# A change to a kernel

A Trainium2 kernel in raw Bass for eight cores. Each change is traced through the code before it is run; then its result is given, and at the end why.

## The inputs

The reference program's inputs, by name, type and shape, before any split over the cores:

~~~text
x: float32 [8, 512, 512]
condB_theta: float32 [8]
condB_phi: float32 [8]
itok_B_34_63: int32 [8]
fside_Bx16xSxS_0: float32 [8, 16, 512, 512]
itok_B_0_15: int32 [8]
condB_dt: float32 [8]
mask_Bx1xSxS_bk0: bool [8, 1, 512, 512]
L1_cond_W_ada: float32 [512, 1024]
L1_cond_b_ada: float32 [1024]
L1_cond_Wq: float32 [512, 512]
L1_cond_bq: float32 [512]
L1_cond_Wk: float32 [512, 512]
L1_cond_bk: float32 [512]
L1_cond_Wv: float32 [512, 512]
L1_cond_bv: float32 [512]
L1_cond_Wo: float32 [512, 512]
L1_cond_bo: float32 [512]
L1_cond_W1: float32 [512, 2048]
L1_cond_b1: float32 [2048]
L1_cond_W2: float32 [2048, 512]
L1_cond_b2: float32 [512]
L1_cond_g2: float32 [512]
L1_cond_beta2: float32 [512]
L2_cond_down_W: float32 [128, 512]
L2_cond_down_b: float32 [128]
L2_cond_up_W: float32 [512, 128]
L2_cond_up_b: float32 [512]
L2_cond_expert_W: float32 [16, 128, 128]
L2_cond_expert_b: float32 [16, 128]
L2_cond_domain_emb: float32 [16, 128]
L2_cond_ln_gamma: float32 [512]
L2_cond_ln_beta: float32 [512]
L3_cond_A_grid: float32 [2, 512, 512]
L3_cond_B_grid: float32 [3, 512, 512]
~~~

## The kernel

This version passes the check below. Parts that the changes do not touch are left out, as marked.

~~~python
import math
from contextlib import ExitStack
import concourse.bass as bass
import concourse.mybir as mybir
from concourse.alu_op_type import AluOpType as ALU
ACT = mybir.ActivationFunctionType
F32 = mybir.dt.float32
F32R = mybir.dt.float32r
BF16 = mybir.dt.bfloat16
I32 = mybir.dt.int32
U8 = mybir.dt.uint8
P = 128
S = 512
D = 512
T = S // P
DT = D // P
HEADS = 16
DH = D // HEADS
GH = P // DH
GROUPS = HEADS // GH
STEPS = GROUPS * T
UNITS = STEPS * GH
FF = 2048
FT = FF // P
QUARTERS = 4
FQ = FT // QUARTERS
ADP = 128
EXPERTS = 16
MASKED = -1.0e30
EPS = 1e-5
HALF = D // 2
HT = HALF // P
TWO_PI_A = 6.28125
TWO_PI_B = 0.00193500518798828125
TWO_PI_C = 2 * math.pi - TWO_PI_A - TWO_PI_B
ROUND = 1.5 * 2.0 ** 23
PI_IN = 3.1415925
COL_B1, COL_BQ = 0, FT
COL_BK = COL_BQ + GROUPS
COL_DOWN_B = COL_BK + GROUPS
COL_FREQ = COL_DOWN_B + 1
COL_EXPERT_B = COL_FREQ + HT
COL_DOMAIN_E = COL_EXPERT_B + EXPERTS
COL_EDGE = COL_DOMAIN_E + EXPERTS
COL_SCALARS = COL_EDGE + 6
COL_INTS = COL_SCALARS + 3
COLUMNS = COL_INTS + 2
ROW_BV, ROW_BO, ROW_G2, ROW_BETA2 = range(4)
ROW_UP_B, ROW_GAMMA, ROW_BETA = range(3)
SCALAR_THETA, SCALAR_PHI, SCALAR_DT = range(3)
PAD = 2
EDGE_OWN, EDGE_OTHER = [3.5, -4.5, 2.5, -0.5], [0.5, -1.5, 1.5, -0.5]
LAST = T - 1
# ... lines 54 to 60 stand in the diff
OUTPUT_GROUPS = [range(GROUPS // 2), range(GROUPS // 2, GROUPS - 1), range(GROUPS - 1, GROUPS)]
EARLY_STAGES = len(OUTPUT_GROUPS) - 1
JOB_OA = JOB_QK + 2 * (GROUPS - 2)
JOB_O = range(JOB_OA + EARLY_STAGES * T, JOB_OA + (EARLY_STAGES + 1) * T)
JOB_H = range(JOB_O[-1] + 1, JOB_O[-1] + 1 + T)
SLOTS = 5
RING = SLOTS * GH
SCORE_BANKS = 3
TURN, TAKE, CONTEXT, TAKE_CTX = 3, 3, 9, 11
DVE_HEADS = (1,)
UNSTACKED = 2 * GH
def slot_v(t):
    return 1 + t
def slot_project(g, which):
    if g == 1:
        return range(which - 1, which)
    first = g * T * GH - 23 + 7 * which
    return range(first, first + 4)
def slot_taken(g, which):
    return slot_project(g, which)[-1] + 1
def slot_oa(stage, j):
    if stage == 0:
        return slot_taken(GROUPS - 1, 1) + 1 + (len(OUTPUT_GROUPS[0]) + 1) * j + j // 3
    return (OUTPUT_GROUPS[stage][-1] + 1) * T * GH + 2 + GH * j
def slot_o(j):
    return UNITS + (0, GH, GH + 2, GH + 3)[j]
W1_ON_POOL = (0, QUARTERS - 1)
W1_AT, W1_LOADED = (14, 30, 43, 53), (8, 11, 14)
W1_FIRST_REST = 23
ON_POOL = range(3, UNITS, 2)
def job_q(g):
    return JOB_QK + 2 * (g - 2) if g >= 2 else JOB_Q0 + 2 * g
def job_k(g):
    return job_q(g) + 1
def by_rows(array):
    return array.rearrange("(p t) d -> p t d", t=T)
def identity(nc, pool, padded, ident, zeroed):
    nc.gpsimd.memset(padded[:, :], 0.0).then_inc(zeroed, 1)
    pool.wait_ge(zeroed, 1)
    return nc.gpsimd.affine_select(out=ident[:, :], in_=ident[:, :], compare_op=ALU.not_equal, fill=1.0,
                                   base=0, pattern=[[-1, P]], channel_multiplier=1)
HI_LO = ((0, 0), (0, 1), (1, 0))
def three(hi_lo_left, hi_lo_right):
    return [(hi_lo_left[i], hi_lo_right[j]) for i, j in HI_LO]
class Shared:
    def __init__(self, nc, ctx):
        def sb(name, shape, dt=F32):
            return ctx.enter_context(nc.sbuf_tensor(name, shape, dt))
        def sem(name):
            return ctx.enter_context(nc.semaphore(name))
        self.padded = sb("padded", [P, P + 2 * PAD])
        self.ident = self.padded[:, PAD:PAD + P]
        self.weights = sb("weights", [P, QUARTERS, 2 * DT * D], F32R)
        self.x1 = sb("x1", [P, T, D])
        self.raw = sb("raw", [P, DT, D])
        self.columns = sb("columns", [P, COLUMNS])
        self.ints = self.columns[:, COL_INTS:COL_INTS + 2].bitcast(I32)
        self.scalars = self.columns[:, COL_SCALARS:COL_SCALARS + 3]
        self.power, self.eps = sb("power", [P, 1]), sb("eps", [P, 1])
        self.stats, self.moments, self.rstd = sb("stats", [P, T, 6]), sb("moments", [P, T, 2]), sb("rstd", [P, T])
        self.w1_in, self.w1_rounded, self.w1_split = sem("w1_in"), sem("w1_rounded"), sem("w1_split")
        self.w2_in = [sem(f"w2_in{i}") for i in range(2)]
        self.ident_made = sem("ident_made")
        self.experts, self.ids = sb("experts", [P, EXPERTS, ADP]), sb("ids", [P, EXPERTS])
        self.expert_in = sem("expert_in")
        self.banks = [ctx.enter_context(nc.psum_tensor(f"shared{i}", [P, 512], F32)) for i in range(SCORE_BANKS)]
    def slot(self, n, part, tiles=DT):
        size = DT * D
# ... lines 129 to 135 stand in the diff
            return at.enter_context(nc.sbuf_tensor("at_" + name, shape, dt))
        def sem(name):
            return ctx.enter_context(nc.semaphore("at_" + name))
        def bank(name):
            return ctx.enter_context(nc.psum_tensor("at_" + name, [P, 512], F32))
        ident, x1, raw = shared.ident, shared.x1, shared.raw
        stats, moments, rstd = shared.stats, shared.moments, shared.rstd
        wv, wq, wk, xt = ([shared.slot(n, part) for part in range(2)] for n in (SLOT_V, SLOT_QW, SLOT_KW, SLOT_X))
        bq_raw, bk = (shared.columns[:, c:c + GROUPS] for c in (COL_BQ, COL_BK))
        KR = 3 * DH
        with ExitStack() as early:
            w_ada = sb("w_ada", [P, DT, 2 * D], at=early)
            mask_in = sb("mask_in", [P, T, S], U8, at=early)
            ada_row = sb("ada_row", [1, 2 * D], at=early)
            ones = sb("ones", [1, P], at=early)
            sb("beside_stacks", [P, 3 * DT * S - DT * 2 * D - T * S // 4 - 2 * D - P], at=early)
            rot = sb("rot", [P, 2, 2, T, P], at=early)
            unshifted = rot[:, :, :, :, :].rearrange("p a b t n -> p (a b t n)").rearrange("p (t n) -> p t n", t=DT)
            diagonal = unshifted[:, 0:2, :].rearrange("p c (t n) -> p c t n", t=DT)
        with ExitStack() as late:
            sb("under_h", [P, 2 * DT * S], at=late)
        stacks = [[sb(f"{n}_stack{i}", [KR, GH, S], F32R) for n in "qk"] for i in range(2)]
        q_stack, k_stack = [s[0] for s in stacks], [s[1] for s in stacks]
        rows = sb("rows", [P, 4, D])
        bv, bo, g2, beta2 = (rows[:, n, :] for n in (ROW_BV, ROW_BO, ROW_G2, ROW_BETA2))
        wo = sb("wo", [P, DT, D])
        masked_add, ident_bf = sb("masked_add", [P, T, S], BF16), sb("ident_bf", [P, P], BF16)
        bq = sb("bq", [P, GROUPS])
        cond_cols = sb("cond_cols", [P, 2 * DT])
        angle, turns, waves = (sb(n, [P, 2, 4]) for n in ("angle", "turns", "waves"))
        unused = sb("unused", [P, 1])
        step_x, silu = sb("step_x", [P, 2]), sb("silu", [P, DT])
        v_sb = sb("v_sb", [P, T, D])
        later_q, later_k = ([sb(f"{n}_{part}", [P, S], F32R)[:, :] for part in ("hi", "lo")] for n in "qk")
        with ExitStack() as early:
            first_q, first_k = ([sb(f"first_{n}_{part}", [P, S], F32R, at=early)[:, :] for part in ("hi", "lo")] for n in "qk")
        ctx_t = sb("ctx_t", [P, GROUPS, S])
        def q_parts(g):
            return later_q if g else first_q
        def k_parts(g):
            return later_k if g else first_k
        probs = sb("probs", [P, RING, S])
        normed, divisors = [probs[:, j, :] for j in range(T)], [probs[:, T + j, 0:P] for j in range(T)]
        probs_t = [sb(f"probs_t{i}", [P, GH, T, P]) for i in range(2)]
        neg_max, sums, spoilt, recip = ([sb(f"{n}{i}", [P, GH]) for i in range(2)]
                                        for n in ("neg_max", "sums", "spoilt", "recip"))
        recip_b = [sb(f"recip_b{i}", [P, P]) for i in range(2)]
        raw_v, raw_k = (p[:, :, :, :].rearrange("p a b c -> p a (b c)") for p in probs_t)
        raw_q = ctx_t[:, :, :]
        ps_s = shared.banks
        ps_p = [bank(f"ps_p{i}") for i in range(2)]
        ps_x = [bank(f"ps_x{i}") for i in range(2)]
        ps_ctx, ps_recip = ([bank[:, n * P:(n + 1) * P] for bank in ps_x] for n in range(2))
        ps_m = bank("ps_m")
        scale_row, shift_row = ps_p
        trig_in, row_in, rows_in, wo_in = sem("trig_in"), sem("row_in"), sem("rows_in"), sem("wo_in")
        norm_rows_in = sem("norm_rows_in")
        ada_in = [sem(f"ada_in{i}") for i in range(DT)]
        raw_in = [sem(f"raw_in{i}") for i in range(3)]
        x_in, mask_landed = [sem(f"x_in{i}") for i in range(2)], sem("mask_landed")
        bias_landed = [sem(f"bias_landed{i}") for i in range(SLOTS)]
        zeroed, consts, chain, waved = sem("zeroed"), sem("consts"), sem("chain"), sem("waved")
        ones_made, cond_made, cond_chain, cond_taken = sem("ones_made"), sem("cond_made"), sem("cond_chain"), sem("cond_taken")
# ... lines 199 to 243 left out
        def rest_w1(engine, ops, q, tiles=range(DT)):
# ... lines 245 to 258 left out
        with nc.Block() as block:
            @block.sync
            def _(sp):
# ... lines 262 to 300 left out
            def _(pool):
# ... lines 302 to 336 left out
            def _(dve):
# ... lines 338 to 346 left out
                then(v.tensor_scalar(step_x[:, 1:2], step_x[:, 0:1], 40.0, None, ALU.mult))
                for c in range(2):
                    v.tensor_scalar(angle[:, c, 0:HT], shared.columns[:, COL_FREQ:COL_FREQ + HT], step_x[:, 1:2], None,
                                    ALU.mult).then_inc(chain, 1)
# ... lines 351 to 353 left out
                for c in range(2):
                    then(v.tensor_scalar(turns[:, c, :], angle[:, c, :], 1 / (2 * math.pi), 0.25 * c, ALU.mult, ALU.add))
                then(v.tensor_scalar(turns[:, :, :], turns[:, :, :], ROUND, None, ALU.add))
                then(v.tensor_scalar(turns[:, :, :], turns[:, :, :], ROUND, None, ALU.subtract))
                for part in (TWO_PI_A, TWO_PI_B, TWO_PI_C):
                    then(v.scalar_tensor_tensor(angle[:, :, :], turns[:, :, :], -part, angle[:, :, :], ALU.mult, ALU.add))
                then(v.tensor_scalar(angle[:, 1, :], angle[:, 1, :], math.pi / 2, None, ALU.add))
                v.tensor_scalar(angle[:, :, :], angle[:, :, :], PI_IN, -PI_IN, ALU.min, ALU.max).then_inc(waved, 1)
                then(v.tensor_scalar(bq[:, :], bq_raw, DH ** -0.5, None, ALU.mult))
# ... lines 363 to 366 left out
                def rotate(i):
                    half = slice(i * HX, (i + 1) * HX)
                    for c in range(2):
# ... lines 370 to 372 left out
                        v.scalar_tensor_tensor(first, first, cos, rot[:, 0, c, half, :], ALU.mult, ALU.add).then_inc(rotated, 1)
                        v.scalar_tensor_tensor(second, second, cos, rot[:, 1, c, half, :], ALU.mult, ALU.subtract).then_inc(rotated, 1)
# ... lines 375 to 380 left out
                def standardise(i):
                    for t in range(i * HX, (i + 1) * HX):
                        dve.wait_ge(rstd_made, t + 1)
                        v.tensor_scalar(x1[:, t, :], x1[:, t, :], moments[:, t, 0:1], rstd[:, t:t + 1],
                                        ALU.subtract, ALU.mult).then_inc(x_ready, 1)
# ... lines 386 to 391 left out
                def take_columns():
                    dve.wait_ge(cond_made, 1)
                    for c, row in enumerate((scale_row, shift_row)):
                        v.tensor_tensor(diagonal[:, c, :, :], row[:, :].rearrange("p (n t) -> p t n", t=DT),
                                        ident[:, :].rearrange("p (o n) -> p o n", o=1).to_broadcast([P, DT, P]), ALU.mult).then_inc(cond_chain, 1)
# ... lines 397 to 403 left out
                def scale_residual(t):
                    if t == 0:
                        dve.wait_ge(job_taken, JOB_X + DT)
                    v.tensor_tensor(in_order(unshifted[:, t, :]), x1[:, t, :].rearrange("p (c f) -> p f c", c=4),
                                    in_order(scale_row[:, :]), ALU.mult).then_inc(residual_chain, 1)
# ... lines 409 to 424 left out
                for t in range(DT):
                    dve.wait_ge(rounded, t + 1)
                    v.scalar_tensor_tensor(unshifted[:, t, :], job_bank(JOB_X + t)[:, :], cond_cols[:, t:t + 1],
                                           xt[0][:, t, :].bitcast(F32), ALU.mult, ALU.subtract).then_inc(unshifted_made, 1)
# ... lines 429 to 431 left out
                v.scalar_tensor_tensor(wq[1], raw_q, DH ** -0.5, wq[0].bitcast(F32), ALU.mult, ALU.subtract).then_inc(queries_split, 1)
# ... lines 433 to 458 left out
                def spoil(s):
                    dve.wait_ge(scores_biased, GH * (s + 1))
                    v.tensor_scalar(spoilt[s % 2][:, :], neg_max[s % 2][:, :], 1.0e10, 0.0, ALU.mult, ALU.mult).then_inc(recip_made, 1)
# ... lines 462 to 469 left out
                def take_ctx(s):
                    g, t = s // T, s % T
                    dve.wait_ge(recip_copied, s + 1)
                    v.tensor_tensor(ctx_t[:, g, t * P:(t + 1) * P], ps_ctx[s % 2], recip_b[s % 2][:, :],
                                    ALU.mult).then_inc(ctx_taken, 1)
# ... lines 475 to 496 left out
                def scale_normal(j):
# ... lines 498 to 501 left out
                    v.scalar_tensor_tensor(normed[j], x1[:, j, :], moments[:, j, 0:1], g2,
                                           ALU.subtract, ALU.mult).then_inc(hid_scaled, 1)
# ... lines 504 to 548 left out
                new_x1(LAST)
                scale_normal(LAST)
# ... lines 551 to 553 left out
            def _(act):
# ... lines 555 to 651 left out
                round_job(JOB_H[LAST], h[0][:, :, LAST * P:])
            @block.tensor
            def _(pe):
# ... lines 655 to 671 left out
                def project(which, g, first=0, last=None):
                    w, cols = (wq, wk)[which], slice(g * P, (g + 1) * P)
                    job((job_q, job_k)[which](g), [(w[i][:, t, cols], xt[j][:, t, :]) for i, j in HI_LO for t in range(DT)],
                        first, last)
                def values(t):
                    cols = slice(t * P, (t + 1) * P)
                    job(JOB_V + t, [(xt[i][:, k, cols], wv[j][:, k, :]) for i, j in HI_LO for k in range(DT)])
# ... lines 679 to 762 left out
                def keep_warm(count):
                    for _ in range(count):
                        nc.tensor.matmul(ps_ctx[0], ident[:, :], ident[:, :], start=True, stop=True)
                pe.wait_ge(shared.ident_made, 3)
                keep_warm(WARM_UP[0])
# ... lines 768 to 773 left out
                keep_warm(WARM_UP[1])
                pe.wait_ge(waved, 3)
                for t in range(DT):
                    pe.wait_ge(ada_in[t], 16)
                    made = cond_rows(silu[:, t:t + 1].to_broadcast([P, P]), w_ada[:, t, :], stop=t == LAST)
                made.then_inc(cond_made, 1)
                for j in range(T):
                    keep_warm(WARM_UP[2 + j])
# ... lines 782 to 786 left out
                keep_warm(WARM_UP[-1])
# ... lines 788 to 798 left out
                for t in range(-1, slot_o(LAST) + 1):
# ... lines 800 to 820 left out
                    for j in range(T):
                        if t == slot_o(j):
                            if j == LAST:
# ... lines 824 to 843 left out
def feed_forward(nc, a, shared, h, out_dram):
    with ExitStack() as ctx:
        def sb(name, shape, dt=F32, at=ctx):
            return at.enter_context(nc.sbuf_tensor("ff_" + name, shape, dt))
# ... lines 848 to 859 left out
        with ExitStack() as late:
            cols, neighbours = sb("cols", [P, 2, W], at=late), sb("neighbours", [P, D], at=late)
            x2t, mix_grid, q = sb("x2t", [P, DT, P], at=late), sb("mix_grid", [P, D], at=late), sb("q", [P, W], at=late)
        sb("under_acts", [P, 2 * S + FQ * D + D])
        by_col = sb("by_col", [P, T, 2, D])
# ... lines 865 to 895 left out
        y_scaled, f_made, f_copied = sem("y_scaled"), sem("f_made"), sem("f_copied")
        grid_in = [sem(f"grid_in{i}") for i in range(4)]
        grid_chain, grids_made, mix_in, centred = sem("grid_chain"), sem("grids_made"), sem("mix_in"), sem("centred")
        row_chain, rows_made, cols_made, edge_chain = sem("row_chain"), sem("rows_made"), sem("cols_made"), sem("edge_chain")
# ... lines 900 to 902 left out
        cols_read, mid_filled = sem("cols_read"), sem("mid_filled")
        slope_diagonals_made, neighbour_chain = sem("slope_diagonals_made"), sem("neighbour_chain")
        out_ready, stored, w2_last_split = sem("out_ready"), sem("stored"), sem("w2_last_split")
        ADAPTER = 2
        ROW_STEPS = 6
        CENTRES = (1, 2, 3, 5)
        def up(t):
            return by_row[:, t, 0, :]
        def dn(t):
            return by_row[:, t, 1, :]
        with nc.Block() as block:
            @block.sync
            def _(sp):
                def load_w2(n, out):
                    sp.dma_start(out[:, :, :], a["L1_cond_W2"][n * D:(n + 1) * D].rearrange("(t p) n -> p t n", p=P)).then_inc(shared.w2_in[n % 2], 16)
                load_w2(1, raw2)
                sp.dma_start(b2[:, :], a["L1_cond_b2"].partition_broadcast(P)).then_inc(b2_in, 16)
                sp.dma_start(down_t[:, :, :], a["down_t"].rearrange("(t p) n -> p t n", p=P)).then_inc(adapter_in, 16)
                sp.dma_start(up_t[:, :], a["up_t"]).then_inc(adapter_in, 16)
                sp.dma_start(rows[:, :, :], a["adapter_rows"].partition_broadcast(P)).then_inc(rows_in, 16)
                sp.dma_start(edges[:, :, :].rearrange("p a b -> p (a b)"), a["edge_weights"].partition_broadcast(P)).then_inc(consts, 16)
                for edge in range(2):
                    sp.dma_start(edge_weights[edge * LOWER:edge * LOWER + EDGE_ROWS, :], a["edge_rows"][edge]).then_inc(consts, 16)
                sp.dma_start(by_col[:, :, 1, :], by_rows(a["L3_cond_B_grid"][1])).then_inc(grid_in[3], 16)
                sp.dma_start(by_col[:, :, 0, :], by_rows(a["L3_cond_A_grid"][1])).then_inc(grid_in[2], 16)
                sp.wait_ge(w2_split, 2)
                load_w2(2, raw)
                sp.wait_ge(w2_split, 4)
                load_w2(3, raw2)
                def load_mix(n):
                    sp.dma_start(mix_grid[:, :], by_rows(a["L3_cond_B_grid"][2])[:, ORDER[n], :]).then_inc(mix_in, 16)
                sp.wait_ge(ff_filled, FT)
                sp.dma_start(by_row[:, :, 0, :], by_rows(a["L3_cond_A_grid"][0])).then_inc(grid_in[0], 16)
                sp.dma_start(by_row[:, :, 1, :], by_rows(a["L3_cond_B_grid"][0])).then_inc(grid_in[1], 16)
                sp.wait_ge(act_split, FT)
                sp.wait_ge(w2_last_split, 2)
                sp.wait_ge(x1_biased, 1)
                load_mix(0)
                def load_edge(n, edge, row):
                    first = edge * LOWER + 2 * n
                    sp.dma_start(edge_rows[first:first + 2, :], by_row[row:row + 1, ORDER[n], :, :]).then_inc(edge_in, 16)
                for n in range(LAST):
                    sp.wait_ge(rows_made, 2 * n + 2)
                    load_mix(n + 1)
                    load_edge(n, 0, 0)
                    load_edge(n, 1, P - 1)
                for n, t in enumerate(ENDS):
                    sp.wait_ge(out_ready, n + 1)
                    sp.dma_start(by_rows(out_dram)[:, t, :], x1[:, t, :]).then_inc(stored, 16)
                sp.wait_ge(stored, 16 * T)
            @block.gpsimd
            def _(pool):
                g_ = nc.gpsimd
                pool.wait_ge(rows_in, 16)
                for n, t in enumerate(ORDER):
                    pool.wait_ge(turned, n + 1)
                    g_.tensor_tensor(x1[:, t, :], x1[:, t, :], up_b, ALU.add).then_inc(x2_biased, 1)
                    if n == LAST:
                        pool.wait_ge(rows_made, 2 * LAST)
                        g_.tensor_tensor(neighbours[:, :], dn(t - 1), up(t + 1), ALU.add).then_inc(neighbours_made, 1)
                    pool.wait_ge(stats_made, 2 * n + 2)
                    g_.tensor_tensor(rstd[:, t:t + 1], moments[:, t, 1:2], shared.eps[:, :], ALU.add).then_inc(rstd_chain, 1)
                    pool.wait_ge(rstd_chain, n + 1)
# ... lines 966 to 976 stand in the diff
                pool.wait_ge(centre_made, CENTRES[LAST] - 1)
                pool.wait_ge(neighbours_made, 1)
                g_.tensor_tensor(centre[:, t, :], centre[:, t, :], neighbours[:, :], ALU.add).then_inc(centre_made, 1)
            @block.vector
            def _(dve):
                v = nc.vector
                done = [0]
                def then(ins):
                    ins.then_inc(pick_chain, 1)
                    done[0] += 1
                    dve.wait_ge(pick_chain, done[0])
                def prepare_experts():
                    then(v.tensor_copy(dom_in[:, :], shared.ints[:, 1:2]))
                    then(v.tensor_scalar(dom[:, :], dom_in[:, :], 0.0, float(EXPERTS - 1), ALU.max, ALU.min))
                    then(v.tensor_tensor(valid[:, :], dom[:, :], dom_in[:, :], ALU.is_equal))
                    dve.wait_ge(shared.expert_in, 32)
                    then(v.tensor_scalar(pick_e[:, :], ids[:, :], dom[:, 0:1], None, ALU.is_equal))
                    then(v.tensor_scalar(pick_b[:, :], pick_e[:, :], valid[:, 0:1], None, ALU.mult))
                    then(v.tensor_scalar(unpicked[:, :], valid[:, :], -1.0, 1.0, ALU.mult, ALU.add))
                    then(v.tensor_tensor(shifts[:, 0, :], columns[:, COL_EXPERT_B:COL_EXPERT_B + EXPERTS], pick_b[:, :], ALU.mult))
                    then(v.tensor_tensor(shifts[:, 1, :], columns[:, COL_DOMAIN_E:COL_DOMAIN_E + EXPERTS], pick_e[:, :], ALU.mult))
                    then(v.tensor_reduce(shift[:, :], shifts[:, :, :], mybir.AxisListType.XY, ALU.add))
                    for out, factor in ((half_dt, 0.5), (quarter_dt, 0.25), (minus_half_dt, -0.5)):
                        then(v.tensor_scalar(out[:, :], shared.scalars[:, SCALAR_DT:SCALAR_DT + 1], factor, None, ALU.mult))
                    then(v.tensor_scalar(expert[0][:, :], ident[:, :], unpicked[:, 0:1], None, ALU.mult))
                def add_expert(e):
                    then(v.scalar_tensor_tensor(expert[(e + 1) % 2][:, :], experts[:, e, :], pick_b[:, e:e + 1],
                                                expert[e % 2][:, :], ALU.mult, ALU.add))
                def rest_w2(n, half, split):
                    dve.wait_ge(w2_rounded, n + 1)
                    tiles = slice(half * FQ // 2, (half + 1) * FQ // 2)
                    v.tensor_tensor(shared.slot(n, 1)[:, tiles], (raw, raw2)[n % 2][:, tiles, :], shared.slot(n, 0)[:, tiles].bitcast(F32),
                                    ALU.subtract).then_inc(split, 1)
                def upwards(grids, landed):
                    for n in landed:
                        dve.wait_ge(grid_in[n], 16)
                    v.tensor_tensor(grids[:, :, 0, :], grids[:, :, 1, :], grids[:, :, 0, :], ALU.subtract).then_inc(grid_chain, 1)
                def downwards(grids, before):
                    dve.wait_ge(grid_chain, before)
                    v.scalar_tensor_tensor(grids[:, :, 1, :], grids[:, :, 1, :], 2.0, grids[:, :, 0, :],
                                           ALU.mult, ALU.subtract).then_inc(grid_chain, 1)
                for i in range(FT):
                    dve.wait_ge(gelu_made, 2 * i + 2)
                    v.tensor_tensor(acts[1][:, i, :], act32[:, i % 2, :], acts[0][:, i, :].bitcast(F32), ALU.subtract).then_inc(act_split, 1)
                    if i == 0:
                        prepare_experts()
                    if i == 2:
                        dve.wait_ge(b2_in, 16)
                        v.tensor_tensor(x1[:, :, :], x1[:, :, :], b2[:, :].unsqueeze(1).to_broadcast([P, T, D]), ALU.add).then_inc(x1_biased, 1)
                    if i % FQ in (1, 2) and i > FQ:
                        rest_w2(i // FQ - 1, i % FQ - 1, w2_split)
                    if i in EXPERTS_AT:
                        first = EXPERTS_AT.index(i) * FQ
                        for e in range(first, first + FQ):
                            add_expert(e)
                    if i == EXPERTS_AT[-1]:
                        v.sem_inc(expert_made, 1)
                        for n, diagonal in enumerate(diagonals):
                            v.tensor_scalar(diagonal, ident[:, :], columns[:, COL_EDGE + n:COL_EDGE + n + 1], None,
                                            ALU.mult).then_inc(diagonals_made, 1)
                        v.tensor_scalar(half_diagonal[:, :], ident[:, :], half_dt[:, 0:1], None, ALU.mult).then_inc(diagonals_made, 1)
                    if i == 11:
                        upwards(by_col, (2, 3))
                    if i == 12:
                        downwards(by_col, 1)
                for half in range(2):
                    rest_w2(QUARTERS - 1, half, w2_last_split)
                def add(out, first, second):
                    return v.tensor_tensor(out, first, second, ALU.add)
                def grids_sum():
                    dve.wait_ge(w2_split, 2 * (QUARTERS - 1))
                    dve.wait_ge(grid_chain, 3)
                    v.scalar_tensor_tensor(centre[:, :, :], by_row[:, :, 1, :], 2.0, by_col[:, :, 0, :], ALU.mult, ALU.add).then_inc(grids_made, 1)
                    dve.wait_ge(grids_made, 1)
                    add(centre[:, :, :], centre[:, :, :], by_col[:, :, 1, :]).then_inc(grids_made, 1)
                def new_x2(n):
                    t = ORDER[n]
                    dve.wait_ge(acc_filled, n + 1)
                    if n == 0:
                        dve.wait_ge(x1_biased, 1)
                    add(x1[:, t, :], acc[n % 2][:, :], x1[:, t, :]).then_inc(x2_made, 1)
                def field(n):
                    t = ORDER[n]
                    f = x1[:, t, :]
                    dve.wait_ge(up_done, n + 1)
                    dve.wait_ge(x2_biased, n + 1)
                    add(f, ps_u[:, :], f).then_inc(y_made, 1)
                    dve.wait_ge(y_made, n + 1)
                    v.bn_stats(stats[:, t, :], f).then_inc(stats_made, 1)
                    dve.wait_ge(stats_made, 2 * n + 1)
                    v.bn_aggr(moments[:, t, :], stats[:, t, :]).then_inc(stats_made, 1)
                    dve.wait_ge(stats_made, 2 * n + 2)
                    v.scalar_tensor_tensor(f, f, moments[:, t, 0:1], gamma, ALU.subtract, ALU.mult).then_inc(y_scaled, 1)
                def end_field(n):
                    t = ORDER[n]
                    f = x1[:, t, :]
                    dve.wait_ge(rstd_made, n + 1)
                    dve.wait_ge(y_scaled, n + 1)
                    v.scalar_tensor_tensor(ps_u[:, :], f, rstd[:, t:t + 1], beta, ALU.mult, ALU.add).then_inc(f_made, 1)
# ... lines 1076 to 1086 stand in the diff
                    v.scalar_tensor_tensor(q[:, 0:W:D + 1], q[:, 0:W:D + 1], 3.0, q[:, 3:D - 1:D - 5], ALU.mult, ALU.add).then_inc(row_chain, 1)
                    dve.wait_ge(row_chain, before + 5)
                    v.tensor_tensor(last_slope if n == LAST else slope[:, :], q[:, 2:W], q[:, 0:D], ALU.subtract).then_inc(row_chain, 1)
                    if n == LAST:
                        return
                    dve.wait_ge(row_chain, before + 6)
                    v.scalar_tensor_tensor(dn(t), slope[:, :], -1.0, dn(t), ALU.mult, ALU.add).then_inc(rows_made, 1)
                    add(up(t), slope[:, :], up(t)).then_inc(rows_made, 1)
                def edge_columns(n):
                    dve.wait_ge(cols_made, 2 * n + 2)
                    for c, (out, first) in enumerate(((0, 1), (D + 1, D + 1 - T))):
                        v.tensor_tensor(col_p[:, c, :, :], cols[:, :, first:first + T],
                                        edges[:, c, :].rearrange("p (a k) -> p a k", a=2), ALU.mult).then_inc(edge_chain, 1)
                    for c, out in enumerate((0, D + 1)):
                        dve.wait_ge(edge_chain, 4 * n + c + 1)
                        v.tensor_reduce(cols[:, 1 - c, out:out + 1], col_p[:, c, :, :], mybir.AxisListType.XY, ALU.add).then_inc(edge_chain, 1)
                def add_columns(n, u, signal):
                    c = centre[:, ORDER[n], :]
                    if u == 0:
                        dve.wait_ge(edge_chain, 4 * n + 4)
                        dve.wait_ge(centre_made, CENTRES[n])
                    else:
                        dve.wait_ge(sums, LAST if n == LAST else n + 1)
                    neighbours_of = cols[:, 0, 2:W] if u == 0 else cols[:, 1, 0:D]
                    v.scalar_tensor_tensor(c, neighbours_of, half_dt[:, 0:1], c, ALU.mult, ALU.add).then_inc(signal, 1)
                upwards(by_row, (0, 1))
                new_x2(0)
                grids_sum()
                downwards(by_row, 3)
                field(0)
                end_field(0)
                for n, t in enumerate(ORDER):
                    if n:
                        field(n)
                        end_field(n)
                    if n < LAST:
                        new_x2(n + 1)
                    row_fields(n)
                    edge_columns(n)
                    if n != LAST - 1:
                        add_columns(n, 0, sums)
                        add_columns(n, 1, tile_done[t] if n == LAST else cols_added)
            @block.scalar
            def _(act):
                def round_w2(n):
                    act.wait_ge(ff_filled, FQ * (n + 1))
                    act.wait_ge(shared.w2_in[n % 2], 16 * (n // 2 + 1))
                    nc.scalar.copy(shared.slot(n, 0), (raw, raw2)[n % 2][:, :, :]).then_inc(w2_rounded, 1)
                for i in range(FT):
                    if i >= 2:
                        act.wait_ge(act_split, i - 1)
                    act.wait_ge(ff_filled, i + 1)
                    for out in (act32[:, i % 2, :], acts[0][:, i, :]):
                        nc.scalar.activation(out, ps_f[i % 3][:, :], ACT.Gelu_apprx_sigmoid,
                                             bias=columns[:, COL_B1 + i:COL_B1 + i + 1]).then_inc(gelu_made, 1)
                    if i % FQ == 0 and i:
                        round_w2(i // FQ - 1)
                round_w2(QUARTERS - 1)
                act.wait_ge(expert_made, 1)
                for n, t in enumerate(ORDER):
                    act.wait_ge(turned, n + 1)
                    nc.scalar.copy(x2t[:, :, :].rearrange("p t n -> p (t n)"), ps_t[:, :]).then_inc(x2t_taken, 1)
# ... lines 1149 to 1155 left out
                    act.wait_ge(f_made, n + 1)
                    nc.scalar.copy(x1[:, t, :], ps_u[:, :]).then_inc(f_copied, 1)
                act.wait_ge(up_done, T)
                for n, diagonal in enumerate(slope_diagonals):
                    weight = columns[:, COL_EDGE + 4 + n:COL_EDGE + 5 + n]
                    nc.scalar.activation(diagonal, ident[:, :], ACT.Identity, scale=weight).then_inc(slope_diagonals_made, 1)
                for t in ENDS:
                    if t in (0, LAST):
                        act.wait_ge(out_filled, 1 if t else 2)
                        tile = (last_out if t else first_out)[:, :]
                    elif t == ORDER[LAST - 1]:
                        act.wait_ge(mid_filled, 1)
                        tile = mid_out[:, :]
                    else:
                        act.wait_ge(tile_done[t], 1)
                        tile = centre[:, t, :]
                    nc.scalar.activation(x1[:, t, :], tile, ACT.Relu).then_inc(out_ready, 1)
            @block.tensor
            def _(pe):
                for i in range(FT):
                    if i % FQ == 0:
                        pe.wait_ge(shared.w1_split, DT * (i // FQ + 1))
                    if i >= 3:
                        pe.wait_ge(gelu_made, 2 * (i - 2))
                    last = feed(nc, shared, h, i, LAST_TOKENS if i < FED else slice(0, S))
                    last.then_inc(ff_filled, 1)
                def turn_x2(n):
                    pe.wait_ge(x2_made, n + 1)
                    if n:
                        pe.wait_ge(x2t_taken, n)
                    for k in range(DT):
                        last = nc.tensor.transpose(ps_t[:, k * P:(k + 1) * P], x1[:, ORDER[n], k * P:(k + 1) * P], ident[:, :])
                    last.then_inc(turned, 1)
                def down(n):
                    pe.wait_ge(x2t_taken, n + 1)
                    if n:
                        pe.wait_ge(mixed_made, n)
                    for k in range(DT):
                        last = nc.tensor.matmul(ps_d[:, 0:P], down_t[:, k, :], x2t[:, k, :], start=(k == 0), stop=(k == DT - 1))
                    last.then_inc(down_done, 1)
                def mix(n):
                    pe.wait_ge(low_made, n + 1)
                    nc.tensor.matmul(ps_d[:, P:2 * P], expert[EXPERTS % 2][:, :], low[:, :], start=True, stop=True).then_inc(mix_done, 1)
                def widen(n):
                    pe.wait_ge(mixed_made, n + 1)
                    if n:
                        pe.wait_ge(row_chain, ROW_STEPS * (n - 1) + 3)
                    nc.tensor.matmul(ps_u[:, :], mixed[:, :], up_t[:, :], start=True, stop=True).then_inc(up_done, 1)
                ADAPTER_AT = {2: turn_x2, 4: down, 6: mix, 8: widen}
                pe.wait_ge(adapter_in, 16 * ADAPTER)
                pe.wait_ge(expert_made, 1)
                for n, t in enumerate(ORDER):
                    if n >= 2:
                        pe.wait_ge(x2_made, n - 1)
                    for i in range(FT):
                        if n == 0:
                            pe.wait_ge(act_split, i + 1)
                            if i % FQ == 0 and i < FT - FQ:
                                pe.wait_ge(w2_split, 2 * (i // FQ + 1))
                            if i == FT - FQ:
                                pe.wait_ge(w2_last_split, 2)
                        if n and i in ADAPTER_AT:
                            ADAPTER_AT[i](n - 1)
                        for k, (lhs, rhs) in enumerate(three([acts[k][:, i, t * P:(t + 1) * P] for k in range(2)],
                                                             [w2[i // FQ][k][:, i % FQ, :] for k in range(2)])):
                            last = nc.tensor.matmul(acc[n % 2][:, :], lhs, rhs, start=(i == 0 and k == 0), stop=(i == FT - 1 and k == 2))
# ... lines 1222 to 1229 stand in the diff
                add_to(first_out, shared.padded[:, PAD - 1:PAD - 1 + P], dn(LAST), start=True)
                down(LAST)
                add_to(last_out, shared.padded[:, PAD + 1:PAD + 1 + P], up(0), start=True)
                mix(LAST)
                pe.wait_ge(cols_added, 2)
                add_to(first_out, ident[:, :], centre[:, 0, :])
                widen(LAST)
                add_to(last_out, ident[:, :], centre[:, LAST, :])
                add_to(mid_out, ident[:, :], dn(0), start=True)
                pe.wait_ge(rows_made, 2 * LAST)
                add_to(first_out, ident[:, :], up(1))
                pe.wait_ge(centre_made, CENTRES[LAST - 1])
                add_to(mid_out, ident[:, :], centre[:, ORDER[LAST - 1], :])
                pe.wait_ge(diagonals_made, 5)
# ... lines 1244 to 1256 stand in the diff
                    add_to(first_out, diagonals[u], field_of(ORDER[LAST]))
                add_to(mid_out, ident[:, :], up(ORDER[LAST]))
                pe.wait_ge(slope_diagonals_made, 2)
                pe.wait_ge(row_chain, ROW_STEPS * T)
                add_to(mid_out, ident[:, :], last_slope, stop=True).then_inc(mid_filled, 1)
                add_to(last_out, slope_diagonals[1], last_slope, stop=True).then_inc(out_filled, 1)
                add_to(first_out, slope_diagonals[0], last_slope, stop=True).then_inc(out_filled, 1)
CORES = 8
WHOLE = ['L1_cond_W_ada', 'L1_cond_b_ada', 'L1_cond_Wq', 'L1_cond_Wk', 'L1_cond_Wv', 'L1_cond_Wo', 'L1_cond_W1',
         'L1_cond_W2', 'L1_cond_b2', 'L3_cond_A_grid', 'L3_cond_B_grid']
def constants():
    import numpy as np
    own, other = EDGE_OWN, EDGE_OTHER
    def weights(t):
        return (other[t], own[t]), (own[LAST - t], other[LAST - t])
    edge_rows, diagonals = np.zeros((2, EDGE_ROWS, P), np.float32), np.zeros((P, 6), np.float32)
    for n, t in enumerate(ORDER):
        for edge, pair in enumerate(weights(t)):
            row = (0, P - 1)[edge]
            if n < LAST:
                edge_rows[edge, 2 * n:2 * n + 2, row] = pair
            else:
                diagonals[row, 2 * edge:2 * edge + 2] = pair
    diagonals[:, 3] += 1
    diagonals[:, 4:6] = diagonals[:, 0:4:2] - diagonals[:, 1:4:2]
    return {
        "freqs": np.exp(np.arange(HALF, dtype=np.float32) * np.float32(-math.log(10000.0) / (HALF - 1))),
        "expert_ids": np.arange(EXPERTS, dtype=np.float32),
        "edge_weights": np.array(other + own + own[::-1] + other[::-1], np.float32),
        "edge_rows": edge_rows,
        "edge_diagonals": diagonals,
    }
def program(nc, a, out_dram):
    with ExitStack() as ctx:
        shared = Shared(nc, ctx)
        with ExitStack() as scope:
            h = [scope.enter_context(nc.sbuf_tensor(f"h_{part}", [P, DT, S], F32R)) for part in ("hi", "lo")]
        attention(nc, a, shared, h)
        feed_forward(nc, a, shared, h, out_dram)
def kernel(**inputs):
    import numpy as np
    import concourse.bacc as bacc
    from concourse.bass_utils import run_bass_kernel_spmd
    given = {n: np.asarray(x) for n, x in inputs.items()}
    made = constants()
    def column(vector):
        return vector.reshape(-1, P).T
    def keys_by_tile(array):
        return array.reshape(*array.shape[:-1], P, T).swapaxes(-1, -2).reshape(array.shape)
    same = {n: given[n] for n in WHOLE}
    shared_columns = np.concatenate([column(given["L1_cond_b1"]), column(given["L1_cond_bq"]), column(given["L1_cond_bk"]),
                                      column(given["L2_cond_down_b"]), column(made["freqs"]),
                                      given["L2_cond_expert_b"].T, given["L2_cond_domain_emb"].T, made["edge_diagonals"]], axis=1)
    same["attention_rows"] = np.stack([given["L1_cond_bv"], given["L1_cond_bo"], given["L1_cond_g2"], given["L1_cond_beta2"]])
    same["adapter_rows"] = np.stack([given["L2_cond_up_b"], given["L2_cond_ln_gamma"], given["L2_cond_ln_beta"]])
    same["experts_t"] = given["L2_cond_expert_W"].transpose(2, 0, 1)
    same["down_t"], same["up_t"] = given["L2_cond_down_W"].T, given["L2_cond_up_W"].T
    same.update({n: made[n] for n in ("expert_ids", "edge_weights", "edge_rows")})
    def columns_of(c):
        ints = np.array([given["itok_B_34_63"][c], given["itok_B_0_15"][c]], np.int32).view(np.float32)
        scalars = np.array([given["condB_theta"][c], given["condB_phi"][c], given["condB_dt"][c]], np.float32)
        rows = np.broadcast_to(np.concatenate([scalars, ints]), (P, 5))
# ... lines 1319 to 1338 left out
~~~

## The check

Each version is built for the chip and then run in the instruction-level simulator with its race detector on. The run must end, and the outputs must be finite and agree with the reference within bounds. A version can fail by a data race, a semaphore race, a deadlock, NaN or inf, wrong values, a read of memory that it has not written, or a refusal by the build. The simulator fills memory that was never written with NaN and refuses most reads of bytes that still belong to an earlier tile.

## Change 1, to the kernel above

~~~diff
--- before.py
+++ after.py
@@ -54,7 +54,7 @@
 W = D + 2
 EDGE_ROWS = 2 * LAST
 ORDER = (0, LAST, 1, 2)
-ENDS = (1, LAST, 2, 0)
+ENDS = (1, 2, LAST, 0)
 JOB_X, JOB_Q0, JOB_K0 = 0, T, T + 1
 JOB_V = T + 4
 JOB_QK = JOB_V + T
@@ -129,7 +129,7 @@
         return self.weights[:, n, part * size:(part + 1) * size].rearrange("p (t n) -> p t n", t=tiles)
 SLOT_V, SLOT_QW, SLOT_KW, SLOT_X = range(4)
 KEYS_ROUNDED, QUERIES_ROUNDED = 1, 2
-WARM_UP, KEEP_WARM = (16, 10, 0, 0, 2, 2, 12), (4, 6)
+WARM_UP, KEEP_WARM = (16, 10, 0, 0, 2, 2, 12), 2
 def attention(nc, a, shared, h):
     with ExitStack() as ctx:
         def sb(name, shape, dt=F32, at=ctx):
@@ -966,11 +966,9 @@
                     g_.tensor_tensor(rstd[:, t:t + 1], rstd[:, t:t + 1], shared.power[:, :], ALU.pow).then_inc(rstd_made, 1)
                     pool.wait_ge(f_copied, n + 1)
                     pool.wait_ge(grid_chain, 2)
-                    if n == LAST:
-                        pool.wait_ge(cols_read, 1)
-                    elif n:
+                    if n and n < LAST:
                         pool.wait_ge(cols_added, n)
-                    for u in range(2):
+                    for u in range(2 if n < LAST else 0):
                         g_.tensor_tensor(cols[:, u, 1:D + 1], by_col[:, t, u, :], x1[:, t, :], ALU.mult).then_inc(cols_made, 1)
                     pool.wait_ge(centred, n + 1)
                     g_.tensor_tensor(centre[:, t, :], centre[:, t, :], x1[:, t, :], ALU.mult).then_inc(centre_made, 1)
@@ -1076,11 +1074,18 @@
                 def row_fields(n):
                     t, before = ORDER[n], ROW_STEPS * n
                     f = ps_u[:, :]
-                    dve.wait_ge(f_copied, n + 1)
+                    if n == LAST:
+                        dve.wait_ge(f_made, n + 1)
+                    else:
+                        dve.wait_ge(f_copied, n + 1)
                     dve.wait_ge(mix_in, 16 * n + 16)
                     v.scalar_tensor_tensor(q[:, 1:D + 1], mix_grid[:, :], quarter_dt[:, 0:1], f, ALU.mult, ALU.mult).then_inc(row_chain, 1)
                     for field_of in (dn, up):
                         v.scalar_tensor_tensor(field_of(t), field_of(t), half_dt[:, 0:1], f, ALU.mult, ALU.mult).then_inc(row_chain, 1)
+                    if n == LAST:
+                        dve.wait_ge(cols_read, 1)
+                        for u in range(2):
+                            v.tensor_tensor(cols[:, u, 1:D + 1], by_col[:, t, u, :], f, ALU.mult).then_inc(cols_made, 1)
                     dve.wait_ge(row_chain, before + 1)
                     v.tensor_tensor(q[:, 0:W:D + 1], q[:, 1:D + 1:D - 1], q[:, 2:D:D - 3], ALU.subtract).then_inc(row_chain, 1)
                     dve.wait_ge(row_chain, before + 4)
@@ -1222,8 +1227,8 @@
                     last.then_inc(acc_filled, 1)
                 def add_to(out, matrix, rows_of, start=False, stop=False):
                     return nc.tensor.matmul(out[:, :], matrix, rows_of, start=start, stop=stop)
-                def keep_warm(n):
-                    for _ in range(KEEP_WARM[n]):
+                def keep_warm():
+                    for _ in range(KEEP_WARM):
                         nc.tensor.matmul(ps_t[:, 0:P], ident[:, :], ident[:, :], start=True, stop=True)
                 turn_x2(LAST)
                 pe.wait_ge(rows_made, 2 * 2)
@@ -1244,13 +1249,12 @@
                 pe.wait_ge(edge_chain, 4 * LAST)
                 add_to(mid_out, half_diagonal[:, :], cols[:, 0, 2:W])
                 add_to(mid_out, half_diagonal[:, :], cols[:, 1, 0:D]).then_inc(cols_read, 1)
-                keep_warm(0)
+                keep_warm()
                 pe.wait_ge(consts, 16 * 3)
                 pe.wait_ge(edge_in, 16 * 2 * LAST)
                 for edge, out in enumerate((first_out, last_out)):
                     part = slice(edge * LOWER, edge * LOWER + EDGE_ROWS)
                     add_to(out, edge_weights[part, :], edge_rows[part, :])
-                keep_warm(1)
                 for u, field_of in ((1, dn), (0, up)):
                     pe.wait_ge(row_chain, ROW_STEPS * LAST + 3 - u)
                     add_to(last_out, diagonals[2 + u], field_of(ORDER[LAST]))
~~~

### Trace

1. The diff, hunk by hunk.
 - `ENDS` becomes `(1, 2, LAST, 0)`. It sets the order of the ACT Relus and output DMAs, touching `x1`, `out_ready` and `stored`.
 - `KEEP_WARM` becomes the integer 2.
 - Pool: for n == LAST the wait on `cols_read` and the two `cols` products go.
 - DVE `row_fields`: for n == LAST the wait is on `f_made` instead of `f_copied`. The two `cols` products move here, read `ps_u`, wait on `cols_read` and increment `cols_made`.
 - PE: `keep_warm()` loses its argument.
 - PE: one call stays, and the call before the edge-diagonal matmuls goes.

2. `ENDS`. With LAST = 3 and `ORDER = (0, 3, 1, 2)`, ACT now does t = 1 (`mid_filled`), t = 2 (`tile_done[2]`), t = 3 (`out_filled` 1) and t = 0 (`out_filled` 2). Can t = 2 block something that it needs itself? `tile_done[2]` comes from `add_columns(3, 1, ...)`, which waits `sums` 3. That comes from `add_columns(3, 0, sums)`, which waits `edge_chain` 16 and `centre_made` 5. Neither needs an ACT Relu. The SP loop uses the same `ENDS`, so `out_ready` n+1 matches the tile stored. The Relu over `x1[:, 2, :]` follows Pool's read of that tile, since `centre_made` 5 follows Pool's product. The order is sound.

3. `keep_warm`. The inner function is `for _ in range(KEEP_WARM)` and the remaining call passes nothing. The attention function defines its own `keep_warm(count)` and its printed calls use `WARM_UP`. The matmuls write `ps_t[:, 0:P]`. ACT's last read of `ps_t` is ordered before them by `pe.wait_ge(x2t_taken, n + 1)` in `down(LAST)`, value 4. The removed call carried no wait or increment. Closed.

4. Counts on `cols_made`. Pool increments twice for n = 0, 1, 2, giving 2, 4, 6. DVE increments twice at n = 3, giving 8. `edge_columns(n)` waits `cols_made` 2n + 2: 2, 4, 6, 8. Can DVE's increments meet an earlier wait? They are issued on DVE after `edge_columns(2)` has waited for 6, so all Pool increments precede them. The wait for 8 needs both DVE increments. No semaphore ambiguity.

5. Pool's remaining waits. `if n and n < LAST` keeps `cols_added` 1 at n = 1 and 2 at n = 2, which `add_columns(0, 1)` and `add_columns(1, 1)` supply. At n = 3 Pool still waits `f_copied` 4 before `centre * x1[:, 2, :]`, so it reads the copied field. The later neighbour add waits `centre_made` 4 and does not touch `cols`.

6. Does DVE's `cols_read` wait form a cycle? Before PE issues that increment it needs `cols_added` 2, `mixed_made` 4, `row_chain` 15 (in `widen(3)`), `rows_made` 6, `centre_made` 3, `diagonals_made` 5 and `edge_chain` 12. The DVE-supplied counts among them, `cols_added`, `row_chain`, `rows_made`, `diagonals_made` and `edge_chain`, are produced by `edge_columns(2)` or earlier, and `field(3)` already needs `widen(3)`. `centre_made` 3 comes from Pool's first three trips. After `cols_read`, PE waits `row_chain` 20 and 21. DVE's q, `dn` and `up` instructions that make 19, 20 and 21 are issued before its `cols_read` wait. No cycle shows.

7. Moved writes to `cols`. Tile 1's readers are `edge_columns(2)` and the two PE matmuls on `cols[:, 0, 2:W]` and `cols[:, 1, 0:D]`. PE waits `edge_chain` 12, then increments `cols_read` on the second matmul, and TensorE matmuls complete in program order. DVE's write to `cols[:, u, 1:D + 1]` therefore follows both. The reductions' outputs at columns 0 and D + 1 are disjoint from it and are covered by the same chain. `by_col` is final: DVE waited `grid_chain` 3 in `grids_sum`, beyond both `by_col` updates. Each new product has one SBUF and one PSUM tensor input with an SBUF output, which is legal on VectorE. `edge_columns(3)` waits for both products.

8. The changed guard on `ps_u`. `end_field(3)` writes `ps_u` on DVE and increments `f_made` to 4. ACT then runs `act.wait_ge(f_made, n + 1)` and `nc.scalar.copy(x1[:, t, :], ps_u[:, :]).then_inc(f_copied, 1)`. In the passing version DVE waited `f_copied` 4 before reading `ps_u`, so ACT's read had finished. Now DVE waits only `f_made` 4 and issues the q product, `dn`, `up` and both `cols` products, all reading `ps_u`.

9. Is that copy ordered against DVE some other way? `mix_in` 64 comes from SP after `rows_made` 6, unrelated to the copy. `cols_read` comes from PE and precedes only the `cols` products; PE's path to it contains no wait on `f_copied` 4. On ACT the copy waits for the same `f_made` 4. No semaphore orders the ACT read against DVE's first three reads in either direction, and both are released by one increment.

10. Does read against read matter? As plain data it does not: both see the bytes covered by `f_made`, and the old wait also protected the copy from the next `widen`, which does not exist after n = 3. As a PSUM access it does. The Trainium skill's page "PSUM — Partial Sum Buffer" says two engines on one bank and quadrant at once raise `PSUM_COLLISION`, with ScalarE read against VectorE read included, and that readers then mostly get wrong data. `ps_u[:, :]` is one `[P, 512]` field, read over all partitions by both engines, so the bank and all four quadrants coincide.

11. Can the accesses miss each other in time? By its printed code ACT has nothing later to do before this copy; lines 1149 to 1155 are left out. `load_mix(3)` was issued after `rows_made` 6, before the last field's statistics chain, so `mix_in` is likely met by then. Overlap is probable, and the absence of an ordering edge is certain.

12. Weighing. The reordered outputs, the `cols_made` counts, the `cols_read` handoff and PE progress all close. The one open fault is the last tile's `ps_u`: the ACT copy and the DVE products share a bank with nothing between them. The doubt is whether the race detector treats two reads of one bank as a conflict, because the values alone would be unaffected in a model without collisions. The forecast is a PSUM bank conflict between ScalarE and VectorE at n = LAST.

Verdict before the run: it fails with a data race (chance of passing: 40 in 100).

### Result

The version failed with a data race.

~~~text
PsumBankConflict: PSUM bank conflict (core 0): DVE READ(ff_ps_u) and the earlier Activation READ(ff_ps_u) both use PSUM bank 7, partitions 0-31, and nothing orders them: the earlier instruction is Activation instruction #243 and engine DVE is only synchronized with Activation instructions through #241.
Prior Instruction I-3246 : ACT TensorCopy wait:S[ff_f_made]>=4 out=[dt.float32@x1_set+1024:[[2048, 128], [1, 512]]] in=[dt.float32@ff_ps_u_set:[[512, 128], [1, 512]]]  update:S[ff_f_copied]++1
Current Instruction I-3106 : DVE TensorScalarPtr wait:S[ff_mix_in]>=64 out=[dt.float32@ff_q_set+1:[[514, 128], [1, 512]]] in=[dt.float32@ff_mix_grid_set:[[512, 128], [1, 512]], dt.float32@ff_quarter_dt_set:[[1, 128], [1, 1]], dt.float32@ff_ps_u_set:[[512, 128], [1, 512]]] op0=AluOpType.mult reverse0=False op1=AluOpType.mult reverse1=False apply_transpose=False is_tensor_scalar_addr=False is_scalar_tensor_tensor=True is_tensor_tensor_scan=False negate_second_output=False  update:S[ff_row_chain]++1
~~~

## Trying a fix

Steps 8 to 10 found this: `I-3246`, ACT's copy behind `f_made` 4, and `I-3106`, DVE's q product behind `mix_in` 64, both read `ff_ps_u` in bank 7. The repair makes DVE wait for `f_copied` 4, before any of its reads.

~~~diff
--- before.py
+++ after.py
@@ -1075,8 +1075,5 @@
                     t, before = ORDER[n], ROW_STEPS * n
                     f = ps_u[:, :]
-                    if n == LAST:
-                        dve.wait_ge(f_made, n + 1)
-                    else:
-                        dve.wait_ge(f_copied, n + 1)
+                    dve.wait_ge(f_copied, n + 1)
                     dve.wait_ge(mix_in, 16 * n + 16)
                     v.scalar_tensor_tensor(q[:, 1:D + 1], mix_grid[:, :], quarter_dt[:, 0:1], f, ALU.mult, ALU.mult).then_inc(row_chain, 1)
~~~

`f_copied` 4 follows the end of ACT's read, so the q, `dn`, `up` and both `cols` products are ordered after it. It also implies `f_made` 4. The copy needs nothing that DVE issues after this wait, so no cycle arises. The moved products, their `cols_read` guard and the `ENDS` order stay. The remaining risk is a second fault in those parts; the printed counts close, which favours a pass. Chance of passing: 92 in 100.

The patched version passed the check.

The run confirms that waiting for `f_copied` 4 supplies the missing order and that the rest of the change passes with it; no hunk was run alone, and the patched version was not run on a chip. The patch cures the fault. It takes back the relaxed wait at n = LAST and leaves the other hunks as they were. That no cycle arises rests partly on ACT's lines 1149 to 1155, which are left out; the run, which ended without a deadlock, agrees with it. "before any of its reads" holds only for the reads in `row_fields`: `field(3)` reads `ps_u` earlier.

## Why change 1 failed

The deciding rule is that two engines may not use one PSUM bank and quadrant unordered, reads included. It stands in the Trainium skill's page "PSUM — Partial Sum Buffer", and the check enforces it. Before the change DVE waited for the copy's own increment on every trip, and that increment comes when the copy completes. A chip can be harmed: the page measures such colliding reads raising an error and mostly returning wrong data. Whether these two overlap in time on a chip is not known.

The trace in hindsight. Steps 8 to 10 decided it and hold. The doubt in step 12, whether two reads count as a conflict, is settled: the race detector reports them. Step 11's likely overlap in time rests partly on left-out ACT lines and is a guess; the verdict needs only the missing order. The patched version keeps the reordered `ENDS`, the single `keep_warm()` call and the moved `cols` products, so its pass agrees with what steps 2 to 7 closed, in the simulator.

To carry over. When a wait is relaxed because both engines only read the data, check whether the buffer is in PSUM: ScalarE and VectorE reads of one bank and quadrant still need an order between them.
